# A change to a kernel

A Trainium2 kernel in Tile. Each change is traced through the code before it is run; then its result is given, and at the end why.

## The inputs

From the reference program:

~~~python
kernel_name = 'mk_conv_seq_d2_conv_nchw128_22acc5'
~~~

The reference program's inputs, by name, type and shape:

~~~text
x: float32 [4, 128, 128, 128]
L0_conv_mlp_w1: float32 [256, 128]
L0_conv_mlp_b1: float32 [256]
L0_conv_mlp_w2: float32 [128, 256]
L0_conv_mlp_b2: float32 [128]
L0_conv_in_proj_w: float32 [512, 128]
L0_conv_conv_w: float32 [256, 1, 4]
L0_conv_conv_b: float32 [256]
L0_conv_x_proj_w: float32 [40, 256]
L0_conv_dt_proj_w: float32 [256, 8]
L0_conv_dt_proj_b: float32 [256]
L0_conv_A_log: float32 [256, 16]
L0_conv_D: float32 [256]
L0_conv_out_proj_w: float32 [128, 256]
L0_conv_gn_w: float32 [128]
L0_conv_gn_b: float32 [128]
L1_conv_gn_gamma: float32 [256]
L1_conv_gn_beta: float32 [256]
L1_conv_agg_w: float32 [128, 256]
L1_conv_agg_b: float32 [128]
L1_conv_wg_w: float32 [4, 128]
L1_conv_wg_b: float32 [4]
L1_conv_filt_w: float32 [4, 128, 128, 65, 2]
L1_conv_residual_weight: float32 []
~~~

## The kernel

This version passes the check below.

~~~python
from collections import defaultdict
from contextlib import ExitStack
from functools import partial
from types import SimpleNamespace
import concourse.bass as bass
import concourse.tile as tile
from concourse import mybir
from concourse._compat import with_exitstack
F32 = mybir.dt.float32
AF = mybir.ActivationFunctionType
ALU = mybir.AluOpType
AX = mybir.AxisListType
PSUM = bass.MemoryType.PSUM
DRAM = bass.MemoryType.DRAM
P = 128
T = 512
DG = 32
SQ = 4
NP = 16
CC = 8
EPS = 1e-5
@with_exitstack
def kernel_body(ctx: ExitStack, tc: tile.TileContext, a: dict, out: bass.AP):
    nc = tc.nc
    x = a["x"]
    B, C, H, W = x.shape
    L = H * W
    NCH = L // T
    DI = a["mlp_w1T"].shape[1]
    NH = DI // P
    NS = (a["x_wT"].shape[1] - a["dt_wT"].shape[0]) // 2
    NG = NS // SQ
    ND = P // DG
    R = a["dt_wT"].shape[0]
    NX = R + 2 * NS
    KC = a["conv_wT"].shape[0]
    HALO = KC - 1
    WF = W // 2 + 1
    NF = a["wg_wT"].shape[1]
    cpool = ctx.enter_context(tc.tile_pool(name="const", bufs=1))
    dpool = ctx.enter_context(tc.tile_pool(name="dram", bufs=1, space=DRAM))
    loads = [0]
    def const(name, shape, src):
        t = cpool.tile(shape, F32, tag=name, name=name)
        eng = (nc.sync, nc.scalar)[loads[0] % 2]
        loads[0] += 1
        eng.dma_start(out=t, in_=src)
        return t
    def col(name):
        n = a[name].shape[0] // P
        return const(name, [P, n], a[name].rearrange("(j p) -> p j", p=P))
    w1 = const("w1", [P, DI], a["mlp_w1T"])
    b1 = col("mlp_b1")
    w2 = const("w2", [P, NH, C], a["mlp_w2T"].rearrange("(j p) c -> p j c", p=P))
    b2 = col("mlp_b2")
    win = const("win", [P, 2 * DI], a["in_wT"])
    cb = col("conv_b")
    wx = const("wx", [P, NH, NX], a["x_wT"].rearrange("(j p) r -> p j r", p=P))
    wdt = const("wdt", [R, DI], a["dt_wT"])
    cwb = const("cwb", [P, KC, DI], a["conv_wT"].partition_broadcast(P))
    bdt = col("dt_b")
    alog = const("alog", [P, NH * NG * ND], a["alog_q"])
    sel = const("sel", [P, DG], a["c_sel"])
    dvec = col("D")
    wo = const("wo", [P, NH, C], a["out_wT"].rearrange("(j p) c -> p j c", p=P))
    gnw = col("gn_w")
    gnb = col("gn_b")
    ident = const("ident", [P, P], a["c_ident"])
    g0 = const("g0", [P, P], a["c_g0"])
    g1 = const("g1", [P, P], a["c_g1"])
    gam = col("gn_gamma")
    bet = col("gn_beta")
    wagg = const("wagg", [P, 2, C], a["agg_wT"].rearrange("(j p) o -> p j o", p=P))
    bagg = col("agg_b")
    wwg = const("wwg", [P, NF], a["wg_wT"])
    bwg = const("bwg", [P, NF], a["wg_b"].partition_broadcast(P))
    resw = const("resw", [P, 1], a["residual_weight"].partition_broadcast(P))
    eps = cpool.tile([P, 1], F32, tag="eps", name="eps")
    nc.vector.memset(eps, EPS)
    ones = cpool.tile([P, P], F32, tag="ones", name="ones")
    nc.vector.memset(ones, 1.0)
    amat = cpool.tile([P, NH * NG * ND], F32, tag="amat", name="amat")
    nc.scalar.activation(amat, alog, AF.Exp)
    nc.vector.tensor_scalar_mul(amat, amat, -1.0)
    diag = cpool.tile([P, NH, P], F32, tag="diag", name="diag")
    for j in range(NH):
        nc.vector.tensor_scalar_mul(diag[:, j, :], ident, dvec[:, j : j + 1])
    wck = cpool.tile([P, KC, DI], F32, tag="wck", name="wck")
    for t in range(KC):
        nc.vector.tensor_mul(wck[:, t, :], win[:, 0:DI], cwb[:, t, :])
    weff0 = cpool.tile([P, C], F32, tag="weff0", name="weff0")
    nc.vector.tensor_scalar_mul(weff0, wagg[:, 0, :], gam[:, 0:1])
    nc.vector.scalar_tensor_tensor(weff0, wagg[:, 1, :], gam[:, 1:2], weff0, ALU.mult, ALU.add)
    bias0 = cpool.tile([P, 1], F32, tag="bias0", name="bias0")
    wts = [cpool.tile([P, NF], F32, tag=f"wts{b}", name=f"wts{b}") for b in range(B)]
    x1 = [dpool.tile([C, H, W], F32, tag=f"x1_{b}", name=f"x1_{b}") for b in range(B)]
    x1flat = [t.rearrange("c h w -> c (h w)") for t in x1]
    xflat = x.rearrange("b c h w -> b c (h w)")
    shared = SimpleNamespace(**{k: v for k, v in locals().items() if k not in ("ctx", "tc")})
    block0(tc, shared)
    block1(tc, shared)
def block0(tc, s):
    nc, B, NCH, NH, NS, NG, ND, R, NX, KC, HALO, C, L, NF, DI = (
        s.nc, s.B, s.NCH, s.NH, s.NS, s.NG, s.ND, s.R, s.NX, s.KC, s.HALO, s.C, s.L, s.NF, s.DI,
    )
    with ExitStack() as ctx:
        def pool(name, bufs, **kw):
            return ctx.enter_context(tc.tile_pool(name=name, bufs=bufs, **kw))
        p1 = pool("p1", 1)
        p2 = pool("p2", 2)
        p4 = pool("p4", 4)
        tiny = pool("tiny", 2)
        dbc = pool("dbc", 2, space=DRAM)
        dob = pool("dob", 2, space=DRAM)
        psp = pool("psp", 2, space=PSUM)
        psy = pool("psy", 1, space=PSUM)
        psd = pool("psd", 2, space=PSUM)
        def psum(n):
            return psp.tile([P, T], F32, tag="pp", name=f"pp_{n}")
        pb0 = psum("bias0")
        for j in range(2):
            nc.tensor.matmul(pb0[:, 0:1], s.wagg[:, j, :], s.bet[:, j : j + 1], start=j == 0, stop=j == 1)
        nc.vector.tensor_add(s.bias0, pb0[:, 0:1], s.bagg)
        st = {}
        stats = {}
        outs = {}
        def replicated(ap):
            return ap.rearrange("d (o t) -> d o t", o=1).to_broadcast([DG, SQ, T])
        def pre(k):
            b, i = divmod(k, NCH)
            d = st[k] = {}
            ps = {}
            def load():
                xt = d["xt"] = p2.tile([P, T], F32, tag="xt", name=f"xt_{k}")
                nc.sync.dma_start(out=xt, in_=s.xflat[b, :, i * T : (i + 1) * T])
            def h1_mm():
                for j in range(NH):
                    ps["h", j] = psum(f"h1_{k}_{j}")
                    nc.tensor.matmul(ps["h", j], s.w1[:, j * P : (j + 1) * P], d["xt"], start=True, stop=True)
            def h1_act():
                d["h1"] = p1.tile([P, NH, T], F32, tag="h1", name=f"h1_{k}")
                for j in range(NH):
                    nc.scalar.activation(d["h1"][:, j, :], ps["h", j], AF.Relu, bias=s.b1[:, j : j + 1])
            def xm_mm():
                ps["xm"] = psum(f"xm_{k}")
                for j in range(NH):
                    nc.tensor.matmul(ps["xm"], s.w2[:, j, :], d["h1"][:, j, :], start=j == 0, stop=j == NH - 1)
            def xm_act():
                xm = d["xm"] = p2.tile([P, HALO + T], F32, tag="xm", name=f"xm_{k}")
                if i == 0:
                    nc.vector.memset(xm[:, 0:HALO], 0.0)
                else:
                    nc.scalar.copy(xm[:, 0:HALO], st[k - 1]["xm"][:, T : T + HALO])
                nc.scalar.activation(xm[:, HALO:], ps["xm"], AF.Identity, bias=s.b2)
            def z_mm():
                for j in range(NH):
                    ps["z", j] = psum(f"z_{k}_{j}")
                    w = s.win[:, DI + j * P : DI + (j + 1) * P]
                    nc.tensor.matmul(ps["z", j], w, d["xm"][:, HALO:], start=True, stop=True)
            def z_act():
                d["zs"] = p2.tile([P, NH, T], F32, tag="zs", name=f"zs_{k}")
                for j in range(NH):
                    nc.scalar.copy(d["zs"][:, j, :], ps["z", j])
            def cv_mm():
                for j in range(NH):
                    ps["cv", j] = psum(f"cv_{k}_{j}")
                    for t in range(KC):
                        w = s.wck[:, t, j * P : (j + 1) * P]
                        nc.tensor.matmul(ps["cv", j], w, d["xm"][:, t : t + T], start=t == 0, stop=t == KC - 1)
            def silu_act():
                u = d["u"] = p2.tile([P, NH, T], F32, tag="u", name=f"u_{k}")
                for j in range(NH):
                    nc.scalar.activation(u[:, j, :], ps["cv", j], AF.Silu, bias=s.cb[:, j : j + 1])
                nc.scalar.activation(d["zs"], d["zs"], AF.Silu)
            def xd_mm():
                ps["xd"] = psum(f"xd_{k}")
                for j in range(NH):
                    nc.tensor.matmul(
                        ps["xd"][0:NX, :], s.wx[:, j, :], d["u"][:, j, :], start=j == 0, stop=j == NH - 1
                    )
            def xd_act():
                xd = d["xd"] = p2.tile([NX, T], F32, tag="xd", name=f"xd_{k}")
                nc.scalar.copy(xd, ps["xd"][0:NX, :])
                bc = d["bc"] = dbc.tile([2, NS, T], F32, tag="bc", name=f"bc_{k}")
                nc.sync.dma_start(out=bc.rearrange("q s t -> (q s) t"), in_=xd[R:NX, :])
            def bc_load():
                for q, tag in enumerate("BC"):
                    t = d[tag] = p2.tile([P, NG, T], F32, tag=f"r{tag}", name=f"r{tag}_{k}")
                    for g in range(NG):
                        nc.sync.dma_start(
                            out=t[:, g, :], in_=d["bc"][q, g * SQ : (g + 1) * SQ, :].partition_broadcast(DG)
                        )
            def dt_mm():
                for j in range(NH):
                    ps["dt", j] = psum(f"dt_{k}_{j}")
                    nc.tensor.matmul(
                        ps["dt", j], s.wdt[:, j * P : (j + 1) * P], d["xd"][0:R, :], start=True, stop=True
                    )
            def dt_act():
                delta = d["dn"] = p1.tile([P, NH, T], F32, tag="delta", name=f"delta_{k}")
                d["dd"] = dbc.tile([2, DI, T], F32, tag="dd", name=f"dd_{k}")
                for j in range(NH):
                    nc.scalar.activation(delta[:, j, :], ps["dt", j], AF.Softplus, bias=s.bdt[:, j : j + 1])
                for j in range(NH):
                    nc.sync.dma_start(out=d["dd"][0, j * P : (j + 1) * P, :], in_=delta[:, j, :])
            def du_pool(j):
                if j == 0:
                    d["dun"] = p1.tile([P, NH, T], F32, tag="du", name=f"du_{k}")
                du = d["dun"][:, j, :]
                nc.gpsimd.tensor_tensor(du, d["dn"][:, j, :], d["u"][:, j, :], ALU.mult)
                nc.sync.dma_start(out=d["dd"][1, j * P : (j + 1) * P, :], in_=du)
            def rep_load(j):
                for q, tag in enumerate(("delta", "du")):
                    t = d[tag, j] = p2.tile([P, ND, T], F32, tag=f"r{tag}", name=f"r{tag}_{k}_{j}")
                    for g in range(ND):
                        r = j * P + g * DG
                        nc.sync.dma_start(out=t[:, g, :], in_=replicated(d["dd"][q, r : r + DG, :]))
            return [
                (-6, "pe", load), (-5, "pe", h1_mm), (-4, "act", h1_act), (-3, "pe", xm_mm), (-2, "act", xm_act),
                (-1, "pe", z_mm), (0, "act", z_act), (1, "pe", cv_mm), (2, "act", silu_act), (3, "pe", xd_mm),
                (4, "act", xd_act), (5, "pe", dt_mm), (5, "act", bc_load), (6, "act", dt_act),
                (7, "pool", partial(du_pool, 0)), (8, "pool", partial(du_pool, 1)),
                (9, "act", partial(rep_load, 0)), (16, "pe", partial(rep_load, 1)),
            ]
        def dbu(u):
            k, r = divmod(u, NH * NG)
            j, g = divmod(r, NG)
            d = st[k]
            hb = d["hb", j, g] = p4.tile([P, ND, T], F32, tag="hb", name=f"hb_{k}_{j}_{g}")
            nc.gpsimd.tensor_tensor(hb, d["du", j], d["B"][:, g : g + 1, :].to_broadcast([P, ND, T]), ALU.mult)
        def pair(n):
            k, r = divmod(n, NP)
            u, m = divmod(r, ND // 2)
            j, g = divmod(u, NG)
            return k, j, g, 2 * m
        def exps(n):
            k, j, g, m = pair(n)
            d = st[k]
            da = d["da", j, g, m] = psd.tile([P, 2, T], F32, tag="da", name=f"da_{k}_{j}_{g}_{m}")
            for q in range(2):
                c = (j * NG + g) * ND + m + q
                nc.scalar.activation(da[:, q, :], d["delta", j][:, m + q, :], AF.Exp, scale=s.amat[:, c : c + 1])
        def scans(n):
            k, j, g, m = pair(n)
            d = st[k]
            hb = d["hb", j, g]
            da = d.pop(("da", j, g, m))
            dve = m > 0 or (j == 0 and g == NG - 1)
            last = d["last", j, g, m] = tiny.tile([P, 2], F32, tag=f"st{j}_{g}_{m}", name=f"st_{k}_{j}_{g}_{m}")
            for q in range(2):
                h = da[:, q, :] if dve else hb[:, m + q, :]
                init = 0.0 if k % NCH == 0 else st[k - 1]["last", j, g, m][:, q : q + 1]
                nc.vector.tensor_tensor_scan(h, da[:, q, :], hb[:, m + q, :], init, ALU.mult, ALU.add)
            cr = d["C"][:, g : g + 1, :].to_broadcast([P, 2, T])
            if dve:
                nc.vector.tensor_copy(last, da[:, :, T - 1])
                nc.vector.tensor_tensor(hb[:, m : m + 2, :], da, cr, ALU.mult)
            else:
                nc.scalar.copy(last, hb[:, m : m + 2, T - 1])
                nc.gpsimd.tensor_tensor(hb[:, m : m + 2, :], hb[:, m : m + 2, :], cr, ALU.mult)
        def sums(n):
            k, j, g, m = pair(n)
            d = st[k]
            if g == m == 0:
                y = d["y", j] = psy.tile([P, T], F32, tag=f"y{j}", name=f"y_{k}_{j}")
                nc.tensor.matmul(y, s.diag[:, j, :], d["u"][:, j, :], start=True, stop=False)
            y = d["y", j]
            for q in range(m, m + 2):
                nc.tensor.matmul(
                    y[q * DG : (q + 1) * DG, :], s.sel, d["hb", j, g][:, q, :], start=False, stop=g == NG - 1
                )
        def post(k):
            b, i = divmod(k, NCH)
            d = st[k]
            def gate(j):
                if j == 0:
                    d["yg"] = p1.tile([P, NH, T], F32, tag="yg", name=f"yg_{k}")
                nc.vector.tensor_mul(d["yg"][:, j, :], d["zs"][:, j, :], d["y", j])
            def o_mm():
                d["po"] = psum(f"o_{k}")
                for j in range(NH):
                    nc.tensor.matmul(d["po"], s.wo[:, j, :], d["yg"][:, j, :], start=j == 0, stop=j == NH - 1)
            def o_act():
                if i == 0:
                    stats[b] = tiny.tile([P, NCH, 6], F32, tag="stats", name=f"stats_{b}")
                    outs[b] = dob.tile([C, L], F32, tag="ob", name=f"ob_{b}")
                d["o"] = p2.tile([P, T], F32, tag="o", name=f"o_{k}")
                nc.scalar.copy(d["o"], d["po"])
                nc.sync.dma_start(out=outs[b][:, i * T : (i + 1) * T], in_=d["o"])
            def o_stats():
                nc.vector.bn_stats(stats[b][:, i, :], d["o"])
                st.pop(k - 1, None)
            return [
                (26, "dve", partial(gate, 0)), (34, "dve", partial(gate, 1)), (35, "pe", o_mm), (36, "act", o_act),
                (38, "dve", o_stats),
            ]
        def group_norm(b, stat, mat, which):
            def small(n, m=1):
                return tiny.tile([P, m], F32, tag=n, name=f"{n}_{which}_{b}")
            mv = small("mv", 2)
            nc.vector.bn_aggr(mv, stat.rearrange("p n q -> p (n q)"))
            ps = psum(f"gm_{which}_{b}")
            nc.tensor.matmul(ps[:, 0:1], mat, mv[:, 0:1], start=True, stop=True)
            mean = small("mean")
            nc.vector.tensor_copy(mean, ps[:, 0:1])
            q = small("q")
            nc.vector.tensor_sub(q, mv[:, 0:1], mean)
            nc.vector.tensor_mul(q, q, q)
            nc.vector.tensor_add(q, q, mv[:, 1:2])
            ps = psum(f"gv_{which}_{b}")
            nc.tensor.matmul(ps[:, 0:1], mat, q, start=True, stop=True)
            rstd = small("rstd")
            nc.scalar.activation(rstd, ps[:, 0:1], AF.Sqrt, bias=s.eps)
            nc.vector.reciprocal(rstd, rstd)
            return mean, rstd
        def finish(b):
            g = {}
            def start():
                mean, rstd = group_norm(b, stats[b], s.g0, 0)
                g["scale"] = tiny.tile([P, 1], F32, tag="scale", name=f"scale_{b}")
                g["bias"] = tiny.tile([P, 1], F32, tag="bias", name=f"bias_{b}")
                nc.vector.tensor_mul(g["scale"], rstd, s.gnw)
                nc.vector.tensor_mul(g["bias"], mean, g["scale"])
                nc.vector.tensor_sub(g["bias"], s.gnb, g["bias"])
                g["stat"] = tiny.tile([P, NCH, 6], F32, tag="stats1", name=f"stats1_{b}")
            def norm_load(i):
                xr = g["x", i] = p4.tile([P, T], F32, tag="xr", name=f"xr_{b}_{i}")
                o = g["o", i] = p4.tile([P, T], F32, tag="of", name=f"of_{b}_{i}")
                nc.sync.dma_start(out=xr, in_=s.xflat[b, :, i * T : (i + 1) * T])
                nc.sync.dma_start(out=o, in_=outs[b][:, i * T : (i + 1) * T])
            def norm_act(i):
                nc.scalar.activation(g["o", i], g["o", i], AF.Silu, bias=g["bias"], scale=g["scale"])
            def norm_dve(i):
                o = g.pop(("o", i))
                nc.vector.tensor_add(o, o, g.pop(("x", i)))
                nc.vector.bn_stats(g["stat"][:, i, :], o)
                nc.sync.dma_start(out=s.x1flat[b][:, i * T : (i + 1) * T], in_=o)
            def middle():
                mean, rstd = group_norm(b, g["stat"], s.g1, 1)
                g["weff"] = tiny.tile([P, C], F32, tag="weff", name=f"weff_{b}")
                nc.vector.tensor_scalar_mul(g["weff"], s.weff0, rstd)
                ps = psum(f"bv_{b}")
                nc.tensor.matmul(ps[:, 0:1], g["weff"], mean, start=True, stop=True)
                g["bv"] = tiny.tile([P, 1], F32, tag="bv", name=f"bv_{b}")
                nc.vector.tensor_sub(g["bv"], s.bias0, ps[:, 0:1])
                g["acc"] = tiny.tile([P, NCH], F32, tag="acc", name=f"acc_{b}")
            def agg_load(i):
                x1 = g["x1", i] = p4.tile([P, T], F32, tag="xr", name=f"x1_{b}_{i}")
                nc.sync.dma_start(out=x1, in_=s.x1flat[b][:, i * T : (i + 1) * T])
            def agg_mm(i):
                ps = g["pa", i] = psum(f"agg_{b}_{i}")
                nc.tensor.matmul(ps, g["weff"], g.pop(("x1", i)), start=True, stop=True)
            def agg_act(i):
                ps = g.pop(("pa", i))
                nc.scalar.activation(ps, ps, AF.Relu, bias=g["bv"], accum_out=g["acc"][:, i : i + 1])
            def end():
                pooled = tiny.tile([P, 1], F32, tag="pooled", name=f"pooled_{b}")
                nc.vector.reduce_sum(pooled, g["acc"], axis=AX.X)
                pbc = tiny.tile([P, P], F32, tag="pbc", name=f"pbc_{b}")
                nc.vector.tensor_scalar(pbc, s.ones, pooled, 1.0 / L, ALU.mult, ALU.mult)
                ps = psum(f"lg_{b}")
                nc.tensor.matmul(ps[:, 0:NF], pbc, s.wwg, start=True, stop=True)
                lg = tiny.tile([P, NF], F32, tag="lg", name=f"lg_{b}")
                nc.vector.tensor_add(lg, ps[:, 0:NF], s.bwg)
                mx = tiny.tile([P, 1], F32, tag="mx", name=f"mx_{b}")
                nc.vector.reduce_max(mx, lg, axis=AX.X)
                nc.vector.tensor_scalar(lg, lg, mx, None, ALU.subtract)
                nc.scalar.activation(lg, lg, AF.Exp)
                nc.vector.reduce_sum(mx, lg, axis=AX.X)
                nc.vector.reciprocal(mx, mx)
                nc.vector.tensor_scalar_mul(s.wts[b], lg, mx)
            todo = [(6, "end", start)]
            for i in range(NCH):
                c = (1 + i // 2) * NP
                r = i % 2
                todo += [
                    (c - 3 + r, "pe", partial(norm_load, i)), (c + 2, "act", partial(norm_act, i)),
                    (c + 2 + 4 * r, "dve", partial(norm_dve, i)),
                ]
            c = (1 + NCH // 2) * NP
            todo.append((c + 6, "end", middle))
            for i in range(NCH):
                r = i % 4 // 2
                todo += [
                    (c + 4 + r, "dve", partial(agg_load, i)), (c + 7 + 2 * r, "pe", partial(agg_mm, i)),
                    (c + 8 + 2 * r, "act", partial(agg_act, i)),
                ]
                if i % 4 == 3:
                    c += NP
            todo.append((c + 6, "end", end))
            return todo
        n_chunks = B * NCH
        todo = defaultdict(list)
        for k in range(n_chunks):
            for at, phase, f in pre(k) + post(k):
                todo[at + (k - 1) * NP, phase].append(f)
        for b in range(B):
            for at, phase, f in finish(b):
                todo[at + (b + 1) * NCH * NP, phase].append(f)
        for n in range(n_chunks * NP):
            todo[n - 1, "exps"].append(partial(exps, n))
            todo[n, "scans"].append(partial(scans, n))
            todo[n + 2, "sums"].append(partial(sums, n))
            if n % 2 == 0:
                todo[n - 2, "dbu"].append(partial(dbu, n // 2))
        slots = [n for n, _ in todo]
        for n in range(min(slots), max(slots) + 1):
            for phase in ("pe", "exps", "act", "pool", "dbu", "scans", "dve", "sums", "end"):
                for f in todo[n, phase]:
                    f()
def block1(tc, s):
    nc, B, C, H, W, WF, NF = s.nc, s.B, s.C, s.H, s.W, s.WF, s.NF
    filt = s.a["filt_w"].rearrange("f c h w q -> h f c (w q)")
    with ExitStack() as ctx:
        def pool(name, bufs, **kw):
            return ctx.enter_context(tc.tile_pool(name=name, bufs=bufs, **kw))
        p1 = pool("fc", 1)
        p2 = pool("f2", 2)
        p3 = pool("f3", 3)
        psa = pool("psa", 2, space=PSUM)
        psx = pool("psx", 2, space=PSUM)
        psz = pool("psz", 2, space=PSUM)
        pso = pool("pso", 2, space=PSUM)
        def const(name, shape):
            t = p1.tile(shape, F32, tag=name, name=name)
            nc.sync.dma_start(out=t, in_=s.a[name])
            return t
        fh = const("c_fh", [H, 2 * H])
        fwr = const("c_fwr", [W, 2 * WF])
        fwi = const("c_fwi", [W, 2 * WF])
        ihc = const("c_ihc", [H, H])
        ihs = const("c_ihs", [H, H])
        iw = const("c_iw", [W, W])
        def load(c0):
            ft = p2.tile([H, NF, CC, 2 * WF], F32, tag="ft", name=f"ft_{c0}")
            for f in range(NF):
                nc.sync.dma_start(out=ft[:, f], in_=filt[:, f, c0 : c0 + CC, :])
            return ft
        def load_x(c0, b):
            xt = p3.tile([H, CC, W], F32, tag="xt1", name=f"xt1_{c0}_{b}", bufs=4)
            nc.sync.dma_start(out=xt, in_=s.x1[b][c0 : c0 + CC].rearrange("c h w -> h c w"))
            return xt
        def forward(c0, b, ft, xt):
            n = f"{c0}_{b}"
            wb = p2.tile([H, CC, 2 * WF], F32, tag="wb", name=f"wb_{n}")
            nc.vector.tensor_scalar_mul(wb, ft[:, 0], s.wts[b][0:H, 0:1])
            for f in range(1, NF):
                nc.vector.scalar_tensor_tensor(wb, ft[:, f], s.wts[b][0:H, f : f + 1], wb, ALU.mult, ALU.add)
            xs = p2.tile([H, CC, 2, WF], F32, tag="xs", name=f"xs_{n}")
            for m in range(0, CC, 2):
                pa = psa.tile([W, 2, 2 * H], F32, tag="pa", name=f"pa_{n}_{m}")
                for q in range(2):
                    nc.tensor.matmul(pa[:, q, :], xt[:, m + q, :], fh, start=True, stop=True)
                sa = p3.tile([W, 2, 2 * H], F32, tag="sa", name=f"sa_{n}_{m}")
                nc.scalar.copy(sa, pa)
                px = psx.tile([H, 2, 2 * WF], F32, tag="px", name=f"px_{n}_{m}")
                for q in range(2):
                    nc.tensor.matmul(px[:, q, :], sa[:, q, 0:H], fwr, start=True, stop=False)
                    nc.tensor.matmul(px[:, q, :], sa[:, q, H:], fwi, start=False, stop=True)
                nc.scalar.copy(xs[:, m : m + 2].rearrange("h c q k -> h c (q k)"), px)
            return wb, xs
        def multiply(c0, b, wb, xs):
            n = f"{c0}_{b}"
            def t(tag, k=WF):
                return p2.tile([H, CC, k], F32, tag=tag, name=f"{tag}_{n}")
            wv = wb.rearrange("h c (k q) -> h c k q", q=2)
            wre, wim = wv[:, :, :, 0], wv[:, :, :, 1]
            sq = p2.tile([H, CC, 2, WF], F32, tag="sq", name=f"sq_{n}")
            nc.scalar.activation(sq, xs, AF.Square)
            re, im = t("re"), t("im")
            nc.gpsimd.tensor_tensor(re, sq[:, :, 0, :], sq[:, :, 1, :], ALU.subtract)
            nc.vector.scalar_tensor_tensor(im, xs[:, :, 0, :], 2.0, xs[:, :, 1, :], ALU.mult, ALU.mult)
            rr, ii, ri, ir = t("rr"), t("ii"), t("ri"), t("ir")
            nc.gpsimd.tensor_tensor(rr, re, wre, ALU.mult)
            nc.vector.tensor_tensor(ii, im, wim, ALU.mult)
            nc.gpsimd.tensor_tensor(ri, re, wim, ALU.mult)
            nc.vector.tensor_tensor(ir, im, wre, ALU.mult)
            y1, y2 = t("y1", W), t("y2", W)
            nc.vector.tensor_tensor(y1[:, :, 0:WF], rr, ii, ALU.subtract)
            nc.gpsimd.tensor_tensor(y1[:, :, WF:], ri[:, :, 1 : WF - 1], ir[:, :, 1 : WF - 1], ALU.add)
            nc.vector.tensor_tensor(y2[:, :, 0:WF], ri, ir, ALU.add)
            nc.gpsimd.tensor_tensor(y2[:, :, WF:], ii[:, :, 1 : WF - 1], rr[:, :, 1 : WF - 1], ALU.subtract)
            return y1, y2
        def inverse(c0, b, xt, y1, y2):
            n = f"{c0}_{b}"
            ot = p2.tile([H, CC, W], F32, tag="ot", name=f"ot_{n}")
            for m in range(0, CC, 4):
                pz = psz.tile([W, 4, H], F32, tag="pz", name=f"pz_{n}_{m}")
                for q in range(4):
                    nc.tensor.matmul(pz[:, q, :], y1[:, m + q, :], ihc, start=True, stop=False)
                    nc.tensor.matmul(pz[:, q, :], y2[:, m + q, :], ihs, start=False, stop=True)
                sz = p3.tile([W, 4, H], F32, tag="sz", name=f"sz_{n}_{m}")
                nc.scalar.copy(sz, pz)
                po = pso.tile([H, 4, W], F32, tag="po", name=f"po_{n}_{m}")
                for q in range(4):
                    nc.tensor.matmul(po[:, q, :], sz[:, q, :], iw, start=True, stop=True)
                nc.vector.scalar_tensor_tensor(
                    ot[:, m : m + 4], xt[:, m : m + 4], s.resw[0:H], po, ALU.mult, ALU.add
                )
            nc.sync.dma_start(out=s.out[b, c0 : c0 + CC].rearrange("c h w -> h c w"), in_=ot)
        units = [(c0, b) for c0 in range(0, C, CC) for b in range(B)]
        fts = {0: load(0)}
        xts = {units[0]: load_x(*units[0])}
        spectra = {}
        for n in range(len(units) + 1):
            if n + 1 < len(units):
                c0, b = units[n + 1]
                if c0 not in fts:
                    fts[c0] = load(c0)
                xts[c0, b] = load_x(c0, b)
            if n < len(units):
                c0, b = units[n]
                spectra[c0, b] = forward(c0, b, fts[c0], xts[c0, b])
            if n:
                u = units[n - 1]
                y1, y2 = multiply(*u, *spectra.pop(u))
                inverse(*u, xts.pop(u), y1, y2)
def _layout(inputs):
    import numpy as np
    v = {k: np.asarray(x) for k, x in inputs.items()}
    p0 = {k[len("L0_conv_"):]: x for k, x in v.items() if k.startswith("L0_conv_")}
    p1 = {k[len("L1_conv_"):]: x for k, x in v.items() if k.startswith("L1_conv_")}
    _, C, H, W = v["x"].shape
    out = {
        "x": v["x"],
        "mlp_w1T": p0["mlp_w1"].T,
        "mlp_w2T": p0["mlp_w2"].T,
        "in_wT": p0["in_proj_w"].T,
        "conv_wT": p0["conv_w"][:, 0, :].T,
        "alog_q": p0["A_log"].reshape(2, 4, 32, 4, 4).transpose(2, 4, 0, 3, 1).reshape(128, 32),
        "x_wT": p0["x_proj_w"].T,
        "dt_wT": p0["dt_proj_w"].T,
        "dt_b": p0["dt_proj_b"],
        "out_wT": p0["out_proj_w"].T,
        "agg_wT": p1["agg_w"].T,
        "wg_wT": p1["wg_w"].T,
        "residual_weight": p1["residual_weight"].reshape(1),
    }
    for k in ("mlp_b1", "mlp_b2", "conv_b", "D", "gn_w", "gn_b"):
        out[k] = p0[k]
    for k in ("gn_gamma", "gn_beta", "agg_b", "wg_b", "filt_w"):
        out[k] = p1[k]
    def groups(n):
        g = np.arange(C) // (C // n)
        return (g[:, None] == g[None, :]) * (n / C)
    def angle(n, rows, cols):
        return 2 * np.pi * ((np.asarray(rows)[:, None] * np.asarray(cols)[None, :]) % n) / n
    h, w, k = np.arange(H), np.arange(W), np.arange(W // 2 + 1)
    ah, aw, ai = angle(H, h, h), angle(W, w, k), angle(W, k, w)
    twice = np.where((k == 0) | (k == W // 2), 1.0, 2.0)[:, None]
    consts = {
        "c_ident": np.eye(C),
        "c_sel": np.repeat(np.eye(32), 4, axis=0),
        "c_g0": groups(4),
        "c_g1": groups(16),
        "c_fh": np.concatenate([np.cos(ah), -np.sin(ah)], 1) / np.sqrt(H),
        "c_fwr": np.concatenate([np.cos(aw), -np.sin(aw)], 1) / np.sqrt(W),
        "c_fwi": np.concatenate([np.sin(aw), np.cos(aw)], 1) / np.sqrt(W),
        "c_ihc": np.cos(ah) / np.sqrt(H),
        "c_ihs": -np.sin(ah) / np.sqrt(H),
        "c_iw": np.concatenate([twice * np.cos(ai), -2.0 * np.sin(ai[1:-1])], 0) / np.sqrt(W),
    }
    out |= {k: np.asarray(x, np.float32) for k, x in consts.items()}
    return {k: np.ascontiguousarray(x) for k, x in out.items()}
def kernel(**inputs):
    import numpy as _np
    import concourse.bacc as _bacc
    from concourse.bass_utils import run_bass_kernel_spmd as _run
    nc = _bacc.Bacc("TRN2", target_bir_lowering=False, num_devices=1)
    arrays, args = {}, {}
    for name, v in _layout(inputs).items():
        arrays[f"in_{name}"] = v
        args[name] = nc.dram_tensor(f"in_{name}", v.shape, mybir.dt.from_np(v.dtype), kind="ExternalInput").ap()
    shape = arrays["in_x"].shape
    out = nc.dram_tensor("out_0", shape, F32, kind="ExternalOutput").ap()
    with tile.TileContext(nc) as tc:
        kernel_body(tc, args, out)
    r = _run(nc, [arrays], core_ids=[0])
    return _np.asarray(r.results[0]["out_0"])
~~~

## The check

Each version is built for the chip and then run in the instruction-level simulator with its race detector on. The run must end, and the outputs must be finite and agree with the reference within bounds. A version can fail by a data race, a semaphore race, a deadlock, NaN or inf, wrong values, a read of memory that it has not written, or a refusal by the build. The simulator fills memory that was never written with NaN and refuses most reads of bytes that still belong to an earlier tile. Tile gives a tile its slot at its first write; tiles of one tag take their slots in the order in which the code first writes them, while other ready work may be reordered; a deadlock over slots is found when the kernel is built.

## Change 1, to the kernel above

~~~diff
--- before.py
+++ after.py
@@ -158,7 +158,7 @@
                     w = s.win[:, DI + j * P : DI + (j + 1) * P]
                     nc.tensor.matmul(ps["z", j], w, d["xm"][:, HALO:], start=True, stop=True)
             def z_act():
-                d["zs"] = p2.tile([P, NH, T], F32, tag="zs", name=f"zs_{k}")
+                d["zs"] = p2.tile([P, NH, T], F32, tag="zs", name=f"zs_{k}", bufs=3)
                 for j in range(NH):
                     nc.scalar.copy(d["zs"][:, j, :], ps["z", j])
             def cv_mm():
@@ -404,10 +404,11 @@
             if n % 2 == 0:
                 todo[n - 2, "dbu"].append(partial(dbu, n // 2))
         slots = [n for n, _ in todo]
-        for n in range(min(slots), max(slots) + 1):
-            for phase in ("pe", "exps", "act", "pool", "dbu", "scans", "dve", "sums", "end"):
-                for f in todo[n, phase]:
-                    f()
+        with tc.manual_schedule():
+            for n in range(min(slots), max(slots) + 1):
+                for phase in ("pe", "exps", "act", "pool", "dbu", "scans", "dve", "sums", "end"):
+                    for f in todo[n, phase]:
+                        f()
 def block1(tc, s):
     nc, B, C, H, W, WF, NF = s.nc, s.B, s.C, s.H, s.W, s.WF, s.NF
     filt = s.a["filt_w"].rearrange("f c h w q -> h f c (w q)")
~~~

### Trace

1. Hunk one: `z_act` requests tag `zs` with `bufs=3`, where pool `p2` gives 2; SBUF tile [128, 2, 512] fp32, 4 KiB per partition. Hunk two: the slot loop of `block0` runs under `tc.manual_schedule()`; its bodies, indices and phase order stay. Every tag first written in that loop is touched: the SBUF pools, `pp`, `y0`, `y1`, `da`, and the DRAM tiles.

2. Space. One more `zs` buffer adds 4 KiB. `alog_q` reshapes to 2·4·32·4·4, so DI=256, NS=16, NH=2, NG=4, ND=4. Per partition: `p1` 4 tags × 4 = 16 KiB; `p2` about 48 × 2 = 96 KiB before the change; `p4` is hb 32 + xr 8 + of 8 = 48 KiB; constants near 20 KiB, `tiny` a few. About 190 KiB after, against roughly 208 KiB usable by the Trainium skill's page on SBUF. It fits. The per-tile `bufs=` keyword already appears in `load_x`.

3. What the block means is not printed; its name indicates that instructions keep the written order. The question is then whether any tag needs a slot whose previous owner is last read later in that order. Let A=(k-1)·16.

4. `zs`: first write at A+0 "act"; last read `gate(1)` at A+34 "dve". With two slots, `zs_{k+2}` would be written at A+32, before A+34: a cycle in strict order. With three, `zs_{k+3}` comes at A+48, after A+34. The first hunk removes exactly this cycle.

5. `pp`, 2 banks. h1 takes two at A-5, read at A-4; xm one at -3, read at -2; z two at -1, read at 0; cv two at 1, read at 2; xd one at 3, read at 4; dt two at 5, read at 6. `o_mm` of chunk k-2 sits at 35, residue 3, beside xd: two live, both read at residue 4 before dt. `agg_mm` takes two at residue 7 (read at 8) and two at 9 (read at 10), before h1 at 11. The `group_norm`, `bv` and `lg` tiles are at residue 6 "end", after `dt_act`, each read at once. Never three live.

6. `da`, 2 slots of two banks: `exps(n+2)` runs at slot n+1, while `scans(n)`, the last reader of da n, runs at slot n. `y0`: written A+18 to A+25 in "sums", read by `gate(0)` at A+26 "dve", rewritten at A+34 "sums". `y1`: A+26 to A+33, read at A+34 "dve", rewritten at A+42. Both single buffers close.

7. `hb`, 4 slots: unit starting at pair n is written at n-2, last read by `sums(n+1)` at n+3; the fourth following unit arrives at n+6. `rdelta`/`rdu`, 2 slots: (k,0) loaded at A+9, last `exps` A+22; (k+1,0) loads at A+25. (k,1) loaded at A+16, last read A+30; (k+1,1) loads at A+32 "pe". A margin of two slots, but positive.

8. Others: `u` is written at A+2, last read by the diag matmul at A+26, reused A+34. `xm` is written at A-2, read up to A+14 by the next chunk's halo copy, reused A+30. `rB`/`rC` load at A+5, are read up to A+31, reused A+37. `yg` spans A+26 to A+35, reused A+42. `h1`, `delta`, `du` end within a few slots. `st` tiles are read one chunk on and reused two on.

9. Producers before consumers in written order: `stats[b]` gets its last `bn_stats` at F+6 "dve", `start` is at F+6 "end", with F=(b+1)·NCH·16. For NCH=8, norm loads span F+13 to F+62 with work ending F+70; `agg_load` begins F+84, `middle` F+86, `agg_mm` F+87, `end` F+118. `xr` has four slots, and four loads per 16 are consumed by residue 9. `st.pop(k - 1)` at A+38 follows the last use at A+31.

10. Waits. Nothing strips dependency tracking in the printed lines; every wait points to something earlier in written order, so in-order engine and DMA queues cannot cycle. No `nc.any` call needs an engine choice, and arithmetic is unaltered.

11. Weighing: the riskiest access is the first write of `zs_{k+2}` at A+32 against `gate(1)` at A+34, closed by `bufs=3`. All other tags have positive distance. Remaining doubt lies in the unprinted meaning of the scheduling block; the forecast is a pass.

Verdict before the run: it passes the check (chance of passing: 86 in 100).

### Result

The version passed the check. It also gave the right result on a Trainium2 chip.

## Why change 1 passed

A near version deadlocked:

~~~text
DeadlockException: Deadlock detected!
Tile pp_cv_2_0_563 (needed by I-564, InstMatmult from kernel.py::169) is waiting for a slot of tag 'pp' of pool 'psp' (bufs=2); all of that tag's slots are held by pp_z_2_0_524, pp_z_2_1_526.
Tile zs_2_551 (needed by I-552, InstTensorCopy from kernel.py::163) is waiting for a slot of tag 'zs' of pool 'p2' (bufs=2); all of that tag's slots are held by zs_0_189, zs_1_285.
If the tiles on a line above must be live at the same time, raise bufs= for their tag or give some of them another tag.
  line 577, in kernel: with tile.TileContext(nc) as tc:
~~~

From that version to this one:

~~~diff
--- before.py
+++ after.py
@@ -159,5 +159,5 @@
                     nc.tensor.matmul(ps["z", j], w, d["xm"][:, HALO:], start=True, stop=True)
             def z_act():
-                d["zs"] = p2.tile([P, NH, T], F32, tag="zs", name=f"zs_{k}")
+                d["zs"] = p2.tile([P, NH, T], F32, tag="zs", name=f"zs_{k}", bufs=3)
                 for j in range(NH):
                     nc.scalar.copy(d["zs"][:, j, :], ps["z", j])
~~~

Under `tc.manual_schedule()` the slot loop's order must not put the release of a slot behind the write that needs it, on the same engine or through work that waits for that engine. The tag that breaks with two buffers is `zs`. With A=(k-1)·16, `z_act` writes the tile at slot A+0 and `gate(1)` makes the last read, `d["zs"][:, j, :]`, at A+34. Chunk k+2 writes its `zs` at A+32, so three tiles are live there. `bufs=3` holds them; the next first write, chunk k+3 at A+48, comes after A+34.

The near version differs only in lacking `bufs=3`. Its message shows `zs_2` waiting while `zs_0` and `zs_1` hold both slots. For k=2 the write falls at slot 16, and `gate(1)` of chunk 0 at slot 18. The copies out of `pp_z_2_0` and `pp_z_2_1` therefore cannot be made, both `pp` slots stay held, and `pp_cv_2_0`, at slot 17, waits too. In the written order the gate that would release `zs_0` stands after both. That the block keeps written order is likely, drawn from this message; the block's definition is not printed. The rule deciding the case, that a tag's tiles share `bufs` slots and wait for a release, comes from the code and the message.

The trace in hindsight. Step 4 decided it: slots A+32 and A+34, two buffers too few, three enough; the near version's message names the same tiles. Step 5's `pp` count also holds on a recount; in the message `pp` waits only behind `zs`. Step 8 recounts correctly: the last `scans` of the chunk reads `C` at A+31, and `u` is reused at A+2+32 = A+34. Steps 6 and 7 recount correctly too. Step 3 guessed the block's meaning and step 9 took NCH=8 as an example; step 10 rested on unprinted dependency tracking. The pass and the message settle the first doubt as likely, and the chip run the last for this input.

To carry over. When a Tile loop is put under `tc.manual_schedule()`, compare for each tag the slot of the last read with the slot where the tile `bufs` places later is first written, in the written order.
